# A change to a kernel

A Trainium2 kernel in raw Bass. Each change is traced through the code before it is run; then its result is given, and at the end why.

## The inputs

From the reference program:

~~~python
kernel_name = 'mk_macaron_d1_jaxref_r8_41a1f5'
~~~

The reference program's inputs, by name, type and shape:

~~~text
L0_attn_hidden_states: float32 [2, 512, 256]
L0_attn_Wq: float32 [256, 2048]
L0_attn_Wk: float32 [256, 2048]
L0_attn_Wv: float32 [256, 2048]
L0_attn_conv_q: float32 [4, 1, 2048]
L0_attn_conv_k: float32 [4, 1, 2048]
L0_attn_conv_v: float32 [4, 1, 2048]
L0_attn_Wb: float32 [256, 16]
L0_attn_Wfa: float32 [256, 128]
L0_attn_Wfb: float32 [128, 2048]
L0_attn_Wga: float32 [256, 128]
L0_attn_Wgb: float32 [128, 2048]
L0_attn_A_log: float32 [1, 1, 16, 1]
L0_attn_dt_bias: float32 [2048]
L0_attn_rms_scale: float32 [128]
L0_attn_Wo: float32 [2048, 256]
L0_ffn_W_base: float32 [256, 256]
L0_ffn_b_base: float32 [256]
L0_ffn_A_s: float32 [256, 16]
L0_ffn_B_s: float32 [16, 256]
L0_ffn_A_r: float32 [6, 256, 16]
L0_ffn_B_r: float32 [6, 16, 256]
L0_ffn_W_router: float32 [256, 6]
L0_ffn_b_router: float32 [6]
~~~

## The kernel

This version passes the check below. Parts that the changes do not touch are left out, as marked.

~~~python
from contextlib import ExitStack
import numpy as np
import concourse.bass as bass
from concourse import mybir
ALU = mybir.AluOpType
ACT = mybir.ActivationFunctionType
F32 = mybir.dt.float32
U8 = mybir.dt.uint8
AX = mybir.AxisListType
ds = bass.ds
P = 128
B, S, HID = 2, 512, 256
H, D = 16, 128
TAPS = 4
E, R, TOP = 6, 16, 2
T = B * S
C = 64
NCH = S // C
KT = HID // P
G = 4
NG = H // G
UN = G * P
HU = UN // 2
LEVELS = [1 << l for l in range(C.bit_length() - 1)]
NL = len(LEVELS)
# ... lines 26 to 28 left out
SCALE = float(D) ** -0.5
SOFT_MAX = 40.0
RW = (1 + E) * R
NROW = RW + 1
# ... lines 33 to 39 stand in the diff
        def sb(name, shape):
# ... lines 41 to 49 stand in the diff
        region = sb("region", [P, 10 * UN])
        def part(k, n=1):
            return region[:, k * UN:(k + n) * UN]
        rows1 = part(0)[:, 0:P]
        rows2 = part(0)[:, P:2 * P]
        junk = part(1, 4).rearrange("p (c d) -> p c d", c=NCH)
        sq = part(0, 2).rearrange("p (a s) -> p a s", a=2)
        rr = part(2, 2).rearrange("p (a s) -> p a s", a=2)
        zc = part(4)
        sp = part(5)
        PADW = TAPS - 1 + S
        pad = region[:, 6 * UN:6 * UN + 2 * PADW].rearrange("p (a s) -> p a s", a=2)
        rs, us, osq, og = (part(k) for k in range(4))
# ... lines 63 to 70 stand in the diff
        negA = sb("negA", [P, H])
        gchan = sb("gchan", [P, DT + 1, G])
        gnegA = sb("gnegA", [P, G])
        w_a = sb("w_a", [P, KT, RW + E])
        w_b = sb("w_b", [NROW, HID])
        w_base = sb("w_base", [P, KT, HID])
        brow = sb("brow", [1, E])
        x = sb("x", [P, NCH, HID])
        gate = sb("gate", [P, NCH, G * D])
        flat_gate = gate[:, :, :].rearrange("p c d -> p (c d)")
        hn = flat_gate[:, 0:NCH * HID].rearrange("p (c d) -> p c d", c=NCH)
# ... lines 82 to 91 left out
        gaT = sb("gaT", [P, NCH, B, C])
        beta16 = sb("beta16", [H, T])
        btok = sb("btok", [P, NCH, H])
        gw = sb("gw", [P, 3, KT, G * D])
        gfb = sb("gfb", [P, G * D])
        ggb = sb("ggb", [P, G * D])
        gwo = sb("gwo", [P, G, HID])
        gsel = sb("gsel", [H, G])
        qkv = sb("qkv", [P, 3, G, B, S])
# ... lines 101 to 119 stand in the diff
        eps_sum = sb("eps_sum", [P, G])
        in_x, in_small, in_ffn, in_low, in_group, in_wo, stored = sems("in_x in_small in_ffn in_low in_group in_wo stored")
        const_ready, ident_ready, pool_chain, dve_chain, act_chain = sems("const_ready ident_ready pool_chain dve_chain act_chain")
        rows_done, chan_ready, nega_ready = sems("rows_done chan_ready nega_ready")
        ln_centred, ln_rstd, ln_ready, ln_tr, hT_act, hT_dve = sems("ln_centred ln_rstd ln_ready ln_tr hT_act hT_dve")
        f_low, f_sub, f_exp, f_hw, f_hwT, f_hwTs, f_out, x_ready = sems("f_low f_sub f_exp f_hw f_hwT f_hwTs f_out x_ready")
        low_done, low_copied, beta_done, beta_exp, beta_ready, beta_turned, beta_copied = sems("low_done low_copied beta_done beta_exp beta_ready beta_turned beta_copied")
        pe_free, dve_free, act_free, pool_free = sems("pe_free dve_free act_free pool_free")
        gprep, wos_ready, state_zero = sems("gprep wos_ready state_zero")
        q_done, k_done, v_done, f_done, b_done, n_done = sems("q_done k_done v_done f_done b_done n_done")
        sq_ready, z_ready, z_exp, z_ln, sp_ready, dec_ready = sems(
# ... lines 131 to 146 stand in the diff
            return [ap[b].rearrange("(c i) d -> i c d", i=C) for b in range(B)]
        def chunk(buf, c):
            return buf[:, :, :, ds(c * C, C)]
        def gbi(ap):
            return ap.rearrange("p (g b i) -> p g b i", g=G, b=B)
        def gd(ap):
            return ap.rearrange("p (g d) -> p g d", g=G)
        def half(ap, h, upper):
            if len(ap.shape) == 3:
                return ap.rearrange("p a (n t) -> p a n t", t=2 * h)[:, :, :, upper * h:upper * h + h]
            return ap.rearrange("p (n t) -> p n t", t=2 * h)[:, :, upper * h:upper * h + h]
        def blocks(ap, h):
# ... lines 159 to 164 stand in the diff
        N_SMALL = 6
        N_LOW = 3
        N_GROUP = 5
        @block.sync
        def _(eng):
            for b in range(B):
                eng.dma_start(x[b * C:(b + 1) * C, :, :], by_batch(a["x"])[b]).then_inc(in_x, 16)
# ... lines 172 to 199 left out
            def output_weights(g):
                eng.dma_start(gwo[:, :, :],
                              a["Wo"].rearrange("(h p) n -> p h n", p=P)[:, ds(g * G, G), :]).then_inc(in_wo, 16)
# ... lines 203 to 210 left out
            for b in range(B):
                eng.dma_start(by_batch(out)[b], x[b * C:(b + 1) * C, :, :]).then_inc(stored, 16)
# ... lines 213 to 219 left out
        def run_slots(eng, slot, g):
            n0 = g * NCH
# ... lines 222 to 232 left out
        def _(eng):
            eng.memset(ones[:, :], 1.0)
            for i, v in enumerate((EPS_L2, EPS_LN)):
                eng.memset(eps[:, i:i + 1], v)
            eng.memset(mhalf[:, :], -0.5)
            eng.memset(eps_sum[:, :], EPS_RMS * D / (SCALE * SCALE))
            eng.memset(ident[:, :], 0.0).then_inc(pool_chain, 1)
            eng.wait_ge(pool_chain, 1)
# ... lines 241 to 289 stand in the diff
                    for b in range(B):
                        i = g * ITEMS + hh * B + b
                        eng.wait_ge(v_taps, i + 1)
                        for tap in range(TAPS - 1):
                            shift = TAPS - 1 - tap
                            o = qkv[:, 2, hh, b, shift:]
# ... lines 296 to 302 stand in the diff
        def _(eng):
            chain = [0]
# ... lines 305 to 308 left out
            def layer_norm(f):
                for k in range(2):
                    i = slice(k * HALF, (k + 1) * HALF)
# ... lines 312 to 316 left out
                    eng.activation(st[:, 4, i], st[:, 3, i], ACT.Exp, scale=-0.5).then_inc(ln_rstd, 1)
                for i in range(2):
                    eng.wait_ge(ln_tr, 4 * f + 2 * i + 1)
                    eng.activation(*move_hT(f, 0, i), ACT.Copy).then_inc(hT_act, 1)
            def feed_forward(j):
                eng.wait_ge(f_sub, j + 1)
                eng.activation(gt[:, :, :], lg[:, :, :], ACT.Exp).then_inc(f_exp, 1)
                for i in range(2):
                    eng.wait_ge(f_hwT, 2 * j + i + 1)
                    eng.activation(hwT[:, i * HALF:(i + 1) * HALF, :].rearrange("p c t -> p (c t)"),
                                   bank[6 + i][0:NROW, :], ACT.Copy).then_inc(f_hwTs, 1)
# ... lines 328 to 331 left out
            eng.activation(negA[:, :], negA[:, :], ACT.Copy, scale=-1.0).then_inc(nega_ready, 1)
# ... lines 333 to 335 left out
            for b in range(B):
                eng.wait_ge(low_done, b + 1)
                eng.activation(faT[:, b * S:(b + 1) * S], bank[4 + b][:, :], ACT.Copy).then_inc(low_copied, 1)
            for b in range(B):
                eng.wait_ge(low_done, B + b + 1)
                eng.activation(gaT[:, :, b, :], bank[6 + b][:, :].rearrange("p (c i) -> p c i", i=C),
                               ACT.Copy).then_inc(low_copied, 1)
            eng.wait_ge(beta_done, 1)
            eng.activation(btok[:, :, :].rearrange("p c h -> p (c h)"), bank[2][:, 0:NCH * H], ACT.Exp,
# ... lines 345 to 351 stand in the diff
                i = g * ITEMS + j
                eng.wait_ge(q_done, i + 1)
# ... lines 354 to 358 left out
                for t in range(2):
# ... lines 360 to 364 left out
                    eng.activation(rr[:, t], rr[:, t], ACT.Exp, scale=-0.5).then_inc(r_ready, 1)
# ... lines 366 to 370 left out
                for tap in range(TAPS):
                    o = vtap[tap] if tap < TAPS - 1 else qkv[:, 2, hh, b, :]
                    last = eng.activation(o, bank[2][:, :], ACT.Copy, scale=gchan[:, 2 * TAPS + tap, hh:hh + 1])
# ... lines 374 to 378 left out
                    eng.wait_ge(dec_ready, i)
                eng.activation(sp, zc, ACT.Ln, bias=1.0).then_inc(z_ln, 1)
# ... lines 381 to 413 stand in the diff
                    eng.activation(osq, bank[5][:, :], ACT.Square).then_inc(osq_ready, 1)
# ... lines 415 to 433 stand in the diff
            with eng.Fori(0, NG) as g:
                n0 = g * NCH
# ... lines 436 to 440 left out
                decays(g * ITEMS + ITEMS - 1, G - 1, B - 1)
                eng.preload_act_table_set(SILU_TANH)
# ... lines 443 to 449 stand in the diff
            layer_norm(2)
            feed_forward(1)
        @block.tensor
        def _(eng):
            def layer_norm(f):
                for i in range(2):
                    eng.wait_ge(ln_ready, 2 * f + i + 1)
                    for kt in range(KT):
                        for c in range(HALF):
# ... lines 459 to 463 left out
            def feed_forward(j):
# ... lines 465 to 484 left out
                for c in range(NCH):
                    o = bank[c // 2][:, (c % 2) * HID:(c % 2 + 1) * HID]
                    if c % HALF == 0:
                        eng.wait_ge(f_hwTs, 2 * j + c // HALF + 1)
# ... lines 489 to 495 left out
            eng.transpose(bank[5][:, 0:nrow2], rows2[0:nrow2, :], ident[0:nrow2, 0:nrow2]).then_inc(rows_done, 1)
# ... lines 497 to 520 left out
            eng.wait_ge(beta_copied, 2)
            eng.wait_ge(const_ready, 1)
            eng.drain().then_inc(pe_free, 1)
            def project(g, hh, b):
# ... lines 525 to 537 left out
                for t in range(2):
# ... lines 539 to 541 left out
                    eng.matmul(bank[5 + t][:, :], ones[:, :], sq[:, t], start=True, stop=True).then_inc(n_done, 1)
# ... lines 543 to 545 left out
                eng.matmul(bank[3][:, :], gfb[:, cols], faT[:, toks], start=True, stop=True).then_inc(f_done, 1)
            def level_products(n, p, l):
# ... lines 548 to 559 stand in the diff
                    last = eng.matmul(unit(bank[6], u), gsel[:, u:u + 1].broadcast_to((H, P)),
                                      beta16[:, ds(c * P, P)],
# ... lines 562 to 614 stand in the diff
                            if gc >= 2:
                                eng.wait_ge(gated, NCH * g + gc - 1)
                            eng.matmul(bank[GATE_BANKS[gc % 2]][:, :], gaT[:, gc].rearrange("p b i -> p (b i)"), ggb[:, :],
# ... lines 618 to 688 stand in the diff
                if step:
# ... lines 690 to 717 stand in the diff
                if following:
                    level_products(n + 1, q, 0)
                if step and scan:
                    eng.wait_ge(x_added, n)
            with eng.Fori(0, NG) as g:
# ... lines 723 to 727 left out
                        project(g, hh, b)
# ... lines 729 to 738 stand in the diff
                eng.drain().then_inc(pe_free, 1)
# ... lines 740 to 742 left out
        def _(eng):
# ... lines 744 to 748 left out
            def layer_norm(f):
                tiles = [slice(i * HALF, (i + 1) * HALF) for i in range(2)]
                for i in tiles:
                    link(eng.tensor_reduce(st[:, 0, i], x[:, i, :], AX.X, ALU.add))
                    link(eng.tensor_scalar(st[:, 1, i], st[:, 0, i], 1.0 / HID, None, ALU.mult))
                    eng.tensor_tensor(hn[:, i], x[:, i, :], spread(st[:, 1, i], HID), ALU.subtract).then_inc(ln_centred, 1)
                for k, i in enumerate(tiles):
                    eng.wait_ge(ln_rstd, 2 * f + k + 1)
                    eng.tensor_tensor(hn[:, i], hn[:, i], spread(st[:, 4, i], HID), ALU.mult).then_inc(ln_ready, 1)
# ... lines 758 to 760 left out
            def feed_forward(j):
# ... lines 762 to 768 left out
                eng.tensor_tensor(lg[:, :, :], lg[:, :, :], spread(sm[:, 0], E), ALU.subtract).then_inc(f_sub, 1)
# ... lines 770 to 806 left out
            eng.tensor_copy(rmsc[:, :], bank[5][:, nrow2:nrow2 + 1]).then_inc(chan_ready, 1)
# ... lines 808 to 811 left out
            eng.reciprocal(btok[:, :, :], btok[:, :, :]).then_inc(beta_ready, 1)
# ... lines 813 to 815 left out
            eng.drain().then_inc(dve_free, 1)
            def item(g, hh, b):
# ... lines 818 to 832 left out
                for t in range(2):
# ... lines 834 to 836 left out
                    eng.tensor_tensor(pad[:, t, TAPS - 1:], bank[t][:, :], rr[:, t], ALU.mult).then_inc(normed, 1)
# ... lines 838 to 842 left out
                eng.tensor_scalar(zc, bank[3][:, :], bias, SOFT_MAX, ALU.add, ALU.min).then_inc(z_ready, 1)
# ... lines 844 to 846 left out
                eng.scalar_tensor_tensor(out=sp, in0=bank[3][:, :], scalar=bias, in1=sp,
                                         op0=ALU.add, op1=ALU.max).then_inc(sp_ready, 1)
                conv(3)
            def decays(n, p, l):
                h = LEVELS[l]
# ... lines 852 to 860 stand in the diff
                eng.tensor_tensor(half(ks[:, p], h, 0), half(ks[:, p], h, 0), spread(upper, h), ALU.mult)
# ... lines 862 to 880 stand in the diff
                    decays(n, p, l)
                def keep(l):
# ... lines 883 to 935 stand in the diff
                    inverse(5)
# ... lines 937 to 943 stand in the diff
            with eng.Fori(0, NG) as g:
                barrier(eng, dve_free, g)
                heads = ds(g * G, G)
# ... lines 947 to 949 left out
                eng.tensor_copy(gsel[:, :], ident[0:H, heads]).then_inc(gprep, 1)
                eng.memset(state[:, :, :], 0.0).then_inc(state_ready, 1)
                eng.wait_ge(gprep, g + 1)
                for hh in range(G):
# ... lines 954 to 960 stand in the diff
                run_slots(eng, slot, g)
                eng.drain().then_inc(dve_free, 1)
# ... lines 963 to 985 left out
~~~

## The check

Each version is built for the chip and then run in the instruction-level simulator with its race detector on. The run must end, and the outputs must be finite and agree with the reference within bounds. A version can fail by a data race, a semaphore race, a deadlock, NaN or inf, wrong values, a read of memory that it has not written, or a refusal by the build. The simulator fills memory that was never written with NaN and refuses most reads of bytes that still belong to an earlier tile. The race detector takes semaphore waits and drains, with what follows from them, as order. Queue order serves between TensorE's matmuls and transposes, except in the row-tile case below; on another engine it does not order a compute instruction's write after an earlier compute instruction's read, whatever the distance. It also counts as data races, when nothing orders them, two engines on one PSUM bank and 32-partition quadrant, reads included; two matmuls from different row tiles of one tiling mode into one bank and quadrant; and two Pool instructions in which different Q7 cores both read or both write the same 16 partitions, the cores being counted from each operand's start partition. A wait on an engine's compute instruction covers its earlier compute instructions. Most reads of SBUF or PSUM bytes last written under another tensor's name are refused, padding included.

## Change 1, to the kernel above

~~~diff
--- before.py
+++ after.py
@@ -33,7 +33,10 @@
 DT = 3 * TAPS
 ITEMS = G * B
 HALF = NCH // 2
-GATE_BANKS = (4, 6)
+GATE_BANKS = (5, 7)
+UC = G * C
+HC = UC // 2
+TT0, NMAT0, AQ0 = 0, 1, NL + 1
 def build(nc, a, out):
     ctx = ExitStack()
     with ctx:
@@ -41,9 +44,10 @@
             return ctx.enter_context(nc.sbuf_tensor(name, shape, F32))
         def sems(names):
             return [ctx.enter_context(nc.semaphore(x)) for x in names.split()]
-        bank = [ctx.enter_context(nc.psum_tensor(f"bank{i}", [P, 512], F32)) for i in range(8)]
+        psum = ctx.enter_context(nc.psum_tensor("psum", [P, 8, 512], F32))
+        bank = [psum[:, i] for i in range(8)]
         ident = sb("ident", [P, P])
-        ident4 = ident[:, :].rearrange("p (o i) -> p o i", o=1).broadcast_to((P, G, P))
+        id64 = sb("id64", [P, UC])
         ones = sb("ones", [P, P])
         masks = ctx.enter_context(nc.sbuf_tensor("masks", [P, NL, HU], U8))
         eps = sb("eps", [P, 2])
@@ -63,8 +67,8 @@
         oT = osq
         sdec = part(4, 2).rearrange("p (b s) -> p b s", b=B)
         kst = part(6)
-        vb = part(7)
-        tmat = part(8)
+        vs = part(7)
+        tmat = part(8)[:, 0:UC]
         es = part(9)
         chan = sb("chan", [P, DT + 1, H])
         rmsc = sb("rmsc", [P, 1])
@@ -101,19 +105,19 @@
         flat_q = qkv[:, 0].rearrange("p g b s -> p (g b s)")
         wfa, wga = (flat_q[:, i * KT * D:(i + 1) * KT * D].rearrange("p (k r) -> p k r", k=KT) for i in range(2))
         wbeta = flat_q[:, 2 * KT * D:2 * KT * D + KT * H].rearrange("p (k r) -> p k r", k=KT)
-        fmasks = qkv[:, 1].rearrange("p g b s -> p (g b s)")[:, 0:NL * HU].rearrange("p (l n) -> p l n", l=NL)
+        fmasks = qkv[:, 1].rearrange("p g b s -> p (g b s)")[:, 0:NL * C].rearrange("p (l n) -> p l n", l=NL)
         dec = sb("dec", [P, G, B, S])
         kq = sb("kq", [P, 2, 2, UN])
         vtap = [kq[:, 0, 0], kq[:, 0, 1], kq[:, 1, 0]]
         ks = sb("ks", [P, 2, UN])
-        qs = sb("qs", [P, UN])
-        vs = qs
+        kraw = sb("kraw", [P, 2, UN])
         tots = [es] + [sb(f"tot{h}", [P, UN // h])[:, :] for h in LEVELS[1:]]
         gamma = sb("gamma", [P, 2, UN // C])
-        nmat = sb("nmat", [P, NL, UN])
-        fmat = sb("fmat", [P, NL - 1, UN])
-        tt = sb("tt", [P, 2, UN])
-        aq = sb("aq", [P, 2, UN])
+        pairs = sb("pairs", [P, NL + 3, UC])
+        tt = pairs[:, TT0:TT0 + 2]
+        nmat = pairs[:, NMAT0:NMAT0 + NL]
+        aq = pairs[:, AQ0:AQ0 + 2]
+        fmat = sb("fmat", [P, NL - 1, UC])
         state = sb("state", [P, B, UN])
         ssq = sb("ssq", [P, 3, G])
         mhalf = sb("mhalf", [P, G])
@@ -131,16 +135,16 @@
             "sq_ready z_ready z_exp z_ln sp_ready dec_ready")
         n_ln, r_ready, normed, conv_chain, conved, v_taps, v_chain, gate_done, gated = sems(
             "n_ln r_ready normed conv_chain conved v_taps v_chain gate_done gated")
-        kb_ready, es_ready, ks_ready, qs_ready, vs_ready, qk_ready, kq_ready = sems(
-            "kb_ready es_ready ks_ready qs_ready vs_ready qk_ready kq_ready")
-        diag_done, diag_ready, level_done, updated, n_ready, aq_ready = sems(
-            "diag_done diag_ready level_done updated n_ready aq_ready")
-        y_done, f_ready, tm_done, tm_ready, tt_done, tt_ready, tt0_ready = sems("y_done f_ready tm_done tm_ready tt_done tt_ready tt0_ready")
-        vt_done, vb_ready, kst_done, kst_ready = sems("vt_done vb_ready kst_done kst_ready")
+        kb_ready, es_ready, kraw_ready, qraw_ready, vs_ready, kq_ready = sems(
+            "kb_ready es_ready kraw_ready qraw_ready vs_ready kq_ready")
+        diag_done, diag_ready, level_done, updated, n_ready = sems("diag_done diag_ready level_done updated n_ready")
+        t0_done, ti_ready = sems("t0_done ti_ready")
+        y_done, f_ready, tm_done, tm_ready, tt_done, tt_ready = sems("y_done f_ready tm_done tm_ready tt_done tt_ready")
+        vt_done, kst_done, kst_ready = sems("vt_done kst_done kst_ready")
         r_done, rs_ready, u_done, us_ready, o_done = sems("r_done rs_ready u_done us_ready o_done")
         sdec_ready, s_done, state_ready = sems("sdec_ready s_done state_ready")
-        osq_ready, ssq_ready, rms_chain, og_ready, on_ready = sems(
-            "osq_ready ssq_ready rms_chain og_ready on_ready")
+        osq_ready, ssq_ready, rms_chain, rms_ready, og_ready, on_ready = sems(
+            "osq_ready ssq_ready rms_chain rms_ready og_ready on_ready")
         ot_done, ot_ready, wo_done, x_added = sems("ot_done ot_ready wo_done x_added")
         block = ctx.enter_context(nc.Block())
         def by_batch(ap):
@@ -159,6 +163,14 @@
             return ap.rearrange("p (n t) -> p n t", t=h)
         def unit(ap, u):
             return ap[:, u * P:(u + 1) * P]
+        def rows(b):
+            return slice(b * C, (b + 1) * C)
+        def cell(ap, b, u):
+            return ap[b * C:(b + 1) * C, u * C:(u + 1) * C]
+        def tokens(b, u):
+            return slice(u * P + b * C, u * P + (b + 1) * C)
+        def pair(first, second):
+            return pairs[:, first:second + 1:second - first]
         def spread(ap, n):
             return ap.rearrange("p (m o) -> p m o", o=1).broadcast_to((ap.shape[0], ap.shape[1], n))
         N_FFN = 8 + KT - 1
@@ -241,49 +253,44 @@
             eng.affine_select(out=ident[:, :], in_=ident[:, :], compare_op=ALU.not_equal, fill=1.0,
                               base=0, pattern=[[-1, P]], channel_multiplier=1).then_inc(ident_ready, 1)
             eng.memset(fmasks, 1.0)
-            eng.memset(nmat[:, :, :], 0.0).then_inc(pool_chain, 1)
+            eng.memset(pairs[:, :, :], 0.0).then_inc(pool_chain, 1)
             eng.wait_ge(pool_chain, 2)
+            for b in range(B):
+                eng.tensor_copy(
+                    id64[rows(b), :].rearrange("p (u i) -> p u i", u=G),
+                    ident[rows(b), rows(b)].rearrange("p (o i) -> p o i", o=1).broadcast_to((C, G, C))).then_inc(pool_chain, 1)
+                eng.wait_ge(pool_chain, 3 + b)
             def level_mask(l, base, step, mult):
                 h = LEVELS[l]
-                v = fmasks[:, l, :].rearrange("p (u n t) -> p u n t", u=G, t=h)
+                v = fmasks[:, l, :].rearrange("p (n t) -> p n t", t=h)
                 return eng.affine_select(out=v, in_=v, compare_op=ALU.is_ge, fill=0.0, base=base,
-                                         pattern=[[0, G], [step, P // (2 * h)], [0, h]], channel_multiplier=mult)
+                                         pattern=[[step, P // (2 * h)], [0, h]], channel_multiplier=mult)
             for l, h in enumerate(LEVELS):
                 last = level_mask(l, 0, -2 * h, 1)
             last.then_inc(pool_chain, 1)
-            eng.wait_ge(pool_chain, 3)
+            eng.wait_ge(pool_chain, 5)
             for l, h in enumerate(LEVELS):
                 level_mask(l, h - 1, 2 * h, -1)
             for l in range(1, NL):
-                last = eng.tensor_copy(gd(fmat[:, l - 1]), ident4)
+                last = eng.tensor_copy(fmat[:, l - 1], id64[:, :])
             last.then_inc(pool_chain, 1)
-            eng.wait_ge(pool_chain, 4)
-            eng.tensor_copy(masks[:, :, :], fmasks).then_inc(const_ready, 1)
+            eng.wait_ge(pool_chain, 6)
+            for b in range(B):
+                for l in range(NL):
+                    last = eng.tensor_copy(
+                        masks[rows(b), l, :].rearrange("p (r i) -> p r i", i=C // 2),
+                        fmasks[rows(b), l, b * C // 2:(b + 1) * C // 2].rearrange(
+                            "p (o i) -> p o i", o=1).broadcast_to((C, 2 * G, C // 2)))
+                last.then_inc(pool_chain, 1)
+                eng.wait_ge(pool_chain, 7 + b)
+            eng.drain().then_inc(const_ready, 1)
             eng.drain().then_inc(pool_free, 1)
             def slot(g, n, c, p, step=True, scan=True, following=True):
-                m, q = n - 1, 1 - p
-                if step:
-                    eng.wait_ge(n_ready, NL * n + 1)
-                    eng.tensor_tensor(gd(tt[:, p]), ident4, gd(nmat[:, 0]), ALU.subtract).then_inc(tt0_ready, 1)
-                if scan:
-                    eng.wait_ge(state_ready, B * m + g + 1)
-                    eng.wait_ge(updated, NL * n)
-                    for b in range(B):
-                        decay = gamma[:, q].rearrange("p (g b) -> p b g", b=B)[:, b, :]
-                        eng.tensor_tensor(gd(sdec[:, b]), gd(state[:, b]), spread(decay, D), ALU.mult).then_inc(sdec_ready, 1)
+                if scan:
                     eng.wait_ge(ssq_ready, n)
                     eng.tensor_tensor(ssq[:, 1], ssq[:, 0], eps_sum[:, :], ALU.add).then_inc(rms_chain, 1)
-                    eng.wait_ge(rms_chain, 2 * n - 1)
-                    eng.tensor_tensor(ssq[:, 2], ssq[:, 1], mhalf[:, :], ALU.pow).then_inc(rms_chain, 1)
-                    eng.wait_ge(rms_chain, 2 * n)
-                    eng.wait_ge(og_ready, n)
-                    eng.tensor_tensor(gd(og), gd(og), spread(ssq[:, 2, :], D), ALU.mult).then_inc(on_ready, 1)
-                if following:
-                    head(n + 1, q)
-            def head(n, p):
-                eng.wait_ge(ks_ready, n + 1)
-                eng.wait_ge(qs_ready, n + 1)
-                eng.tensor_tensor(kq[:, p, 1], ks[:, p], qs[:, :], ALU.mult).then_inc(qk_ready, 1)
+                    eng.wait_ge(rms_chain, n)
+                    eng.tensor_tensor(ssq[:, 2], ssq[:, 1], mhalf[:, :], ALU.pow).then_inc(rms_ready, 1)
             with eng.Fori(0, NG) as g:
                 barrier(eng, pool_free, g)
                 for hh in range(G):
@@ -296,7 +303,6 @@
                             if tap:
                                 eng.wait_ge(v_chain, (TAPS - 1) * i + tap)
                             eng.tensor_tensor(o, o, vtap[tap][:, 0:S - shift], ALU.add).then_inc(v_chain, 1)
-                head(g * NCH, 0)
                 run_slots(eng, slot, g)
                 eng.drain().then_inc(pool_free, 1)
         @block.scalar
@@ -345,7 +351,8 @@
                            scale=-1.0).then_inc(beta_exp, 1)
             for i in range(2):
                 eng.wait_ge(beta_turned, i + 1)
-                eng.activation(beta16[:, i * HALF * P:(i + 1) * HALF * P], bank[i][0:H, :], ACT.Copy).then_inc(beta_copied, 1)
+                eng.activation(beta16[:, i * HALF * P:(i + 1) * HALF * P], bank[i][0:H, :], ACT.Copy,
+                               scale=-1.0).then_inc(beta_copied, 1)
             eng.drain().then_inc(act_free, 1)
             def item(g, hh, b):
                 j = hh * B + b
@@ -381,33 +388,54 @@
             def decays(i, hh, b):
                 eng.wait_ge(sp_ready, i + 1)
                 eng.activation(dec[:, hh, b], sp, ACT.Exp, scale=gnegA[:, hh:hh + 1]).then_inc(dec_ready, 1)
-            def head(n, c, p):
-                eng.activation(gbi(ks[:, p]), chunk(qkv[:, 1], c), ACT.Silu).then_inc(ks_ready, 1)
-                eng.activation(gbi(qs[:, :]), chunk(qkv[:, 0], c), ACT.Silu).then_inc(qs_ready, 1)
+            def head(n, c):
+                eng.activation(gbi(kraw[:, 0]), chunk(qkv[:, 1], c), ACT.Silu).then_inc(kraw_ready, 1)
+                eng.activation(gbi(kraw[:, 1]), chunk(qkv[:, 0], c), ACT.Silu).then_inc(qraw_ready, 1)
                 eng.activation(gbi(es), chunk(dec, c), ACT.Copy).then_inc(es_ready, 1)
+            def fill_tt(p):
+                eng.activation(tt[:, p], id64[:, :], ACT.Copy).then_inc(ti_ready, 1)
             def slot(g, n, c, p, step=True, scan=True, following=True):
                 m, q = n - 1, 1 - p
                 def inverse(l):
                     h = LEVELS[l]
                     if l < NL - 1:
                         eng.wait_ge(tm_done, (NL - 2) * n + l)
-                        eng.activation(half(tmat, h, 0), blocks(bank[3][:, 0:HU], h), ACT.Copy).then_inc(tm_ready, 1)
+                        eng.activation(half(tmat, h, 0), blocks(bank[3][:, 0:HC], h), ACT.Copy).then_inc(tm_ready, 1)
                     eng.wait_ge(tt_done, (NL - 1) * n + l)
-                    eng.activation(half(tt[:, p], h, 1), blocks(bank[2][:, HU:UN], h), ACT.Copy).then_inc(tt_ready, 1)
+                    eng.activation(half(tt[:, p], h, 1), blocks(bank[2][:, UC + HC:2 * UC], h), ACT.Copy).then_inc(
+                        tt_ready, 2 if l == 1 else 1)
                 def gates(*chunks):
                     if not scan:
                         for gc in chunks:
                             eng.wait_ge(gate_done, NCH * g + gc + 1)
                             eng.activation(gate[:, gc], bank[GATE_BANKS[gc % 2]][:, :], ACT.Tanh, scale=0.5).then_inc(gated, 1)
-                if step:
-                    eng.wait_ge(kq_ready, n + 1)
-                    eng.activation(gbi(vs[:, :]), chunk(qkv[:, 2], c), ACT.Silu).then_inc(vs_ready, 1)
-                if scan:
+                def decay_state(b):
+                    for u in range(G):
+                        last = eng.activation(unit(sdec[:, b], u), unit(state[:, b], u), ACT.Copy,
+                                              scale=gamma[:, q, u * B + b:u * B + b + 1])
+                    last.then_inc(sdec_ready, 1)
+                if scan:
+                    eng.wait_ge(state_ready, B * m + g + 1)
+                    eng.wait_ge(updated, NL * n)
+                    decay_state(0)
+                    eng.wait_ge(r_done, n)
+                    eng.activation(rs, bank[4][:, :], ACT.Copy).then_inc(rs_ready, 1)
+                if step:
+                    eng.wait_ge(t0_done, n + 1)
+                    eng.activation(tmat, bank[2][:, 0:UC], ACT.Copy).then_inc(tm_ready, 2)
+                if scan:
+                    decay_state(1)
                     eng.wait_ge(u_done, n)
                     eng.activation(us, bank[4][:, :], ACT.Copy).then_inc(us_ready, 1)
+                if step:
+                    if scan:
+                        eng.wait_ge(vt_done, n)
+                    eng.activation(gbi(vs), chunk(qkv[:, 2], c), ACT.Silu).then_inc(vs_ready, 1)
                 gates(0, 1)
                 if step:
                     inverse(1)
+                if following:
+                    fill_tt(q)
                 gates(2, 3)
                 if scan:
                     eng.wait_ge(o_done, n)
@@ -415,19 +443,27 @@
                 if step:
                     inverse(2)
                 if following:
-                    eng.wait_ge(vt_done, n + 1)
+                    eng.wait_ge(kq_ready, n + 1)
+                    eng.wait_ge(diag_done, n + 1)
                     eng.wait_ge(updated, NL * n + 1)
-                    head(n + 1, c + 1, q)
+                    head(n + 1, c + 1)
                 gates(4)
                 if step:
                     inverse(3)
                 gates(5, 6)
                 if scan:
+                    eng.wait_ge(rms_ready, n)
+                    eng.wait_ge(og_ready, n)
+                    for u in range(G):
+                        last = eng.activation(unit(og, u), unit(og, u), ACT.Copy, scale=ssq[:, 2, u:u + 1])
+                    last.then_inc(on_ready, 1)
+                gates(7)
+                if step:
+                    inverse(4)
+                if scan:
                     eng.wait_ge(ot_done, n)
                     eng.activation(oT, bank[7][:, :], ACT.Copy).then_inc(ot_ready, 1)
-                gates(7)
-                if step:
-                    inverse(4)
+                if step:
                     eng.wait_ge(kst_done, n + 1)
                     eng.activation(kst, bank[7][:, :], ACT.Copy).then_inc(kst_ready, 1)
                     inverse(5)
@@ -443,7 +479,8 @@
                 eng.wait_ge(conved, 2 * ITEMS * g + 2 * ITEMS)
                 eng.wait_ge(v_chain, (TAPS - 1) * ITEMS * g + (TAPS - 1) * ITEMS)
                 eng.wait_ge(dec_ready, ITEMS * g + ITEMS)
-                head(n0, 0, 0)
+                head(n0, 0)
+                fill_tt(0)
                 run_slots(eng, slot, g)
                 eng.preload_act_table_set(LN_EXP)
                 eng.drain().then_inc(act_free, 1)
@@ -548,12 +585,14 @@
                 h = LEVELS[l]
                 if l == 0:
                     eng.wait_ge(kq_ready, n + 1)
+                    eng.wait_ge(kb_ready, n + 1)
                 else:
                     eng.wait_ge(updated, NL * n + l)
-                o = bank[l % 2][:, :].rearrange("p (a u t) -> p a u t", a=2, u=G)
+                o = bank[l % 2][:, 0:UC].rearrange("p (a u n t) -> p a u n t", a=2, u=G, t=h)
                 for u in range(G):
-                    last = eng.matmul(o[:, :, u, :].rearrange("p a (n t) -> p a n t", t=h), unit(ks[:, p], u),
-                                      half(kq[:, p, :, u * P:(u + 1) * P], h, 1), start=True, stop=True)
+                    for b in range(B):
+                        last = eng.matmul(o[rows(b), :, u], ks[:, p, tokens(b, u)],
+                                          half(kq[:, p, :, tokens(b, u)], h, 1), start=True, stop=True)
                 last.then_inc(level_done, 1)
             def head_beta(c):
                 for u in range(G):
@@ -562,53 +601,55 @@
                                       start=True, stop=True)
                 last.then_inc(b_done, 1)
             def head_diagonal(n, p):
-                eng.wait_ge(qk_ready, n + 1)
+                eng.wait_ge(kb_ready, n + 1)
+                eng.wait_ge(qraw_ready, n + 1)
                 for u in range(G):
-                    last = eng.matmul(bank[5][:, u:u + 1], unit(kq[:, p, 1], u), ones[:, 0:1], start=True, stop=True)
+                    for b in range(B):
+                        last = eng.matmul(cell(bank[1][:, UC:2 * UC], b, u), ks[:, p, tokens(b, u)],
+                                          kraw[:, 1, tokens(b, u)], start=True, stop=True)
                 last.then_inc(diag_done, 1)
             def slot(g, n, c, p, step=True, scan=True, following=True):
                 m, q = n - 1, 1 - p
                 def level(l):
                     level_products(n, p, l)
+                def invert_pairs():
+                    eng.wait_ge(const_ready, 1)
+                    eng.wait_ge(n_ready, NL * n + 1)
+                    for u in range(G):
+                        for b in range(B):
+                            last = eng.matmul(cell(bank[2][:, 0:UC], b, u), cell(tt[:, p], b, u), id64[rows(b), 0:C],
+                                              start=True, stop=True)
+                    last.then_inc(t0_done, 1)
                 def inverse_y(l):
                     h = LEVELS[l]
+                    eng.wait_ge(const_ready, 1)
                     eng.wait_ge(n_ready, NL * n + l + 1)
-                    if l == 1:
-                        eng.wait_ge(f_ready, NL * n + 1)
-                    elif l:
-                        eng.wait_ge(tm_ready, (NL - 2) * n + l - 1)
-                        eng.wait_ge(tt_ready, (NL - 1) * n + l - 1)
-                    elif scan:
-                        eng.wait_ge(tt_ready, (NL - 1) * n)
-                    for u in range(G):
-                        if l == 0:
-                            last = eng.transpose(unit(bank[2], u), unit(nmat[:, 0], u), ident[:, :])
-                        else:
-                            last = eng.matmul(bank[2][:, u * C:(u + 1) * C].rearrange("p (n t) -> p n t", t=h),
-                                              unit(nmat[:, l], u), half(unit(tmat, u), h, 0), start=True, stop=True)
+                    eng.wait_ge(tm_ready, NL * n + l + 1)
+                    o = bank[2][:, UC:UC + HC].rearrange("p (u n t) -> p u n t", u=G, t=h)
+                    for u in range(G):
+                        for b in range(B):
+                            last = eng.matmul(o[rows(b), u], cell(nmat[:, l], b, u), half(cell(tmat, b, u), h, 0),
+                                              start=True, stop=True)
                     last.then_inc(y_done, 1)
                 def inverse_t(l):
                     h = LEVELS[l]
+                    eng.wait_ge(const_ready, 1)
                     eng.wait_ge(f_ready, NL * n + l + 1)
-                    if l == 1:
-                        eng.wait_ge(tt0_ready, n + 1)
-                    else:
-                        eng.wait_ge(tt_ready, (NL - 1) * n + l - 1)
+                    if l > 1:
+                        eng.wait_ge(tt_ready, NL * n + l)
                     if l < NL - 1:
+                        o = bank[3][:, 0:HC].rearrange("p (u n t) -> p u n t", u=G, t=h)
                         for u in range(G):
-                            last = eng.matmul(bank[3][:, u * C:(u + 1) * C].rearrange("p (n t) -> p n t", t=h),
-                                              unit(tt[:, p], u), half(unit(fmat[:, l - 1], u), h, 0), start=True, stop=True)
+                            for b in range(B):
+                                last = eng.matmul(o[rows(b), u], cell(tt[:, p], b, u), half(cell(fmat[:, l - 1], b, u), h, 0),
+                                                  start=True, stop=True)
                         last.then_inc(tm_done, 1)
-                    for u in range(G):
-                        last = eng.matmul(bank[2][:, HU + u * C:HU + (u + 1) * C].rearrange("p (n t) -> p n t", t=h),
-                                          unit(fmat[:, l - 1], u), half(unit(tt[:, p], u), h, 1), start=True, stop=True)
+                    o = bank[2][:, UC + HC:2 * UC].rearrange("p (u n t) -> p u n t", u=G, t=h)
+                    for u in range(G):
+                        for b in range(B):
+                            last = eng.matmul(o[rows(b), u], cell(fmat[:, l - 1], b, u), half(cell(tt[:, p], b, u), h, 1),
+                                              start=True, stop=True)
                     last.then_inc(tt_done, 1)
-                def state_add(b):
-                    rows = slice(b * C, (b + 1) * C)
-                    for u in range(G):
-                        last = eng.matmul(unit(bank[6], u), unit(kst, u)[rows, :], unit(us, u)[rows, :],
-                                          start=True, stop=True)
-                    last.then_inc(s_done, 1)
                 def gates(*chunks):
                     if not scan:
                         for gc in chunks:
@@ -618,71 +659,76 @@
                                        start=True, stop=True).then_inc(gate_done, 1)
                 if scan:
                     eng.wait_ge(state_ready, B * m + g + 1)
-                    for b in range(B):
-                        for u in range(G):
-                            last = eng.matmul(unit(bank[4], u)[b * C:(b + 1) * C, :],
-                                              kq[:, q, 0, u * P + b * C:u * P + (b + 1) * C],
-                                              unit(state[:, b], u), start=True, stop=True)
+                    eng.wait_ge(updated, NL * n)
+                    for u in range(G):
+                        for b in range(B):
+                            last = eng.matmul(unit(bank[4], u)[rows(b), :], kq[:, q, 0, tokens(b, u)], unit(state[:, b], u),
+                                              start=False, stop=True, skip_group_check=True)
                     last.then_inc(r_done, 1)
                 if step:
                     level(1)
-                    inverse_y(0)
+                    invert_pairs()
                 gates(0, 1)
                 if scan:
-                    if step:
-                        eng.wait_ge(diag_ready, n + 1)
-                    for b in range(B):
-                        for u in range(G):
-                            eng.matmul(unit(bank[5], u)[b * C:(b + 1) * C, :],
-                                       kq[:, q, 1, u * P + b * C:u * P + (b + 1) * C],
-                                       unit(state[:, b], u), start=(u == 0), stop=False, skip_group_check=True)
+                    for u in range(G):
+                        for b in range(B):
+                            eng.matmul(unit(bank[5], u)[rows(b), :], kq[:, q, 1, tokens(b, u)], unit(state[:, b], u),
+                                       start=(u == 0), stop=False, skip_group_check=True)
                 if step:
                     level(2)
+                if scan:
+                    eng.wait_ge(const_ready, 1)
+                    eng.wait_ge(rs_ready, n)
+                    eng.wait_ge(tt_ready, NL * n)
+                    for u in range(G):
+                        for b in range(B):
+                            last = eng.matmul(unit(bank[4], u)[rows(b), :], cell(tt[:, q], b, u), unit(rs, u)[rows(b), :],
+                                              start=True, stop=True)
+                    last.then_inc(u_done, 1)
+                if step:
                     inverse_y(1)
-                if scan:
-                    eng.wait_ge(rs_ready, n)
-                    eng.wait_ge(tt_ready, (NL - 1) * n)
-                    for u in range(G):
-                        last = eng.matmul(unit(bank[4], u), unit(tt[:, q], u), unit(rs, u), start=True, stop=True)
-                    last.then_inc(u_done, 1)
                 gates(2)
                 if step:
+                    level(3)
                     inverse_t(1)
-                    level(3)
                 gates(3)
                 if scan:
+                    eng.wait_ge(const_ready, 1)
                     eng.wait_ge(us_ready, n)
-                    eng.wait_ge(aq_ready, NL * n)
-                    for u in range(G):
-                        last = eng.matmul(unit(bank[5], u), unit(aq[:, q], u), unit(us, u), start=False, stop=True,
-                                          skip_group_check=True)
+                    eng.wait_ge(n_ready, NL * n)
+                    for u in range(G):
+                        for b in range(B):
+                            last = eng.matmul(unit(bank[5], u)[rows(b), :], cell(aq[:, q], b, u), unit(us, u)[rows(b), :],
+                                              start=False, stop=True, skip_group_check=True)
                     last.then_inc(o_done, 1)
                 if step:
                     inverse_y(2)
                 gates(4)
                 if scan:
                     eng.wait_ge(kst_ready, n)
-                    state_add(0)
-                if step:
+                    for u in range(G):
+                        for b in range(B):
+                            last = eng.matmul(unit(bank[6 + b], u), unit(kst, u)[rows(b), :], unit(us, u)[rows(b), :],
+                                              start=True, stop=True)
+                    last.then_inc(s_done, 1)
+                if step:
+                    eng.wait_ge(vs_ready, n + 1)
+                    for u in range(G):
+                        for b in range(B):
+                            last = eng.matmul(unit(bank[4], u)[rows(b), :], vs[:, tokens(b, u)], ident[:, :],
+                                              start=(u == 0), stop=False, skip_group_check=True)
+                    last.then_inc(vt_done, 1)
+                    level(4)
                     inverse_t(2)
-                    level(4)
-                    eng.wait_ge(vs_ready, n + 1)
-                    for u in range(G):
-                        last = eng.transpose(unit(bank[7], u), unit(vs, u), ident[:, :])
-                    last.then_inc(vt_done, 1)
                     inverse_y(3)
                 gates(5)
-                if scan:
-                    eng.wait_ge(state_ready, B * m + g + 2)
-                    state_add(1)
-                if step:
+                if step:
+                    level(5)
                     inverse_t(3)
-                    level(5)
                 gates(6)
-                if step:
-                    eng.wait_ge(vb_ready, n + 1)
                 if scan:
                     eng.wait_ge(on_ready, n)
+                    eng.wait_ge(state_ready, B * n + g + 1)
                     for u in range(G):
                         last = eng.transpose(unit(bank[7], u), unit(og, u), ident[:, :])
                     last.then_inc(ot_done, 1)
@@ -690,28 +736,27 @@
                     inverse_y(4)
                 gates(7)
                 if following:
-                    eng.wait_ge(state_ready, B * n + g + 1)
-                    if not scan:
-                        eng.wait_ge(gated, NCH * g + NCH)
+                    if scan:
+                        eng.wait_ge(state_ready, B * n + g + 1)
                     head_beta(c + 1)
                 if step:
                     inverse_t(4)
                     eng.wait_ge(updated, NL * n + NL)
-                if scan:
-                    eng.wait_ge(ot_ready, n)
-                if step:
+                    if scan:
+                        eng.wait_ge(ot_ready, n)
+                    else:
+                        eng.wait_ge(gated, NCH * g + NCH)
                     for u in range(G):
                         last = eng.transpose(unit(bank[7], u), unit(ks[:, p], u), ident[:, :])
                     last.then_inc(kst_done, 1)
                 if following:
-                    if scan:
-                        eng.wait_ge(og_ready, n)
                     head_diagonal(n + 1, q)
                 if step:
                     inverse_y(5)
                 if scan:
-                    for u in range(G):
-                        last = eng.matmul(bank[4][:, 0:HID], unit(oT, u), gwo[:, u, :], start=(u == 0), stop=(u == G - 1))
+                    eng.wait_ge(ot_ready, n)
+                    for u in range(G):
+                        last = eng.matmul(bank[3][:, HC:HC + HID], unit(oT, u), gwo[:, u, :], start=(u == 0), stop=(u == G - 1))
                     last.then_inc(wo_done, 1)
                 if step:
                     inverse_t(5)
@@ -729,10 +774,10 @@
                 last_item = ITEMS * g + ITEMS
                 eng.wait_ge(n_ln, 2 * last_item)
                 head_beta(0)
-                head_diagonal(g * NCH, 0)
                 eng.wait_ge(normed, 2 * last_item)
                 eng.wait_ge(v_taps, last_item)
                 eng.wait_ge(sp_ready, last_item)
+                head_diagonal(g * NCH, 0)
                 level_products(g * NCH, 0, 0)
                 eng.wait_ge(wos_ready, g + 1)
                 run_slots(eng, slot, g)
@@ -852,9 +897,10 @@
                 lower, upper = (tots[l].rearrange("p (n t) -> p n t", t=2)[:, :, i] for i in range(2))
                 nb = HU // h
                 if l:
-                    eng.wait_ge(aq_ready, NL * n + l)
+                    eng.wait_ge(n_ready, NL * n + l)
                 else:
                     eng.wait_ge(diag_ready, n + 1)
+                    eng.wait_ge(ti_ready, n + 1)
                 eng.wait_ge(level_done, NL * n + l + 1)
                 eng.tensor_tensor(half(kq[:, p], h, 1), half(kq[:, p], h, 1),
                                   lower.rearrange("p (a n o) -> p a n o", a=1, o=1).broadcast_to((P, 2, nb, h)), ALU.mult)
@@ -862,19 +908,23 @@
                 eng.tensor_tensor(tots[l + 1] if l < NL - 1 else gamma[:, p], lower, upper, ALU.mult).then_inc(updated, 1)
             def keep_pairs(n, p, l):
                 h = LEVELS[l]
-                mask = blocks(masks[:, l], h)
-                eng.copy_predicated(half(nmat[:, l], h, 1), mask, blocks(bank[l % 2][:, 0:HU], h)).then_inc(n_ready, 1)
-                eng.copy_predicated(half(aq[:, p], h, 1), mask, blocks(bank[l % 2][:, HU:UN], h)).then_inc(aq_ready, 1)
+                if l == 0:
+                    o = pair(TT0 + p, AQ0 + p)
+                else:
+                    o = pair(NMAT0 + l, AQ0 + p)
+                mask = masks[:, l].rearrange("p (a n t) -> p a n t", a=2, t=h)
+                eng.copy_predicated(half(o, h, 1), mask,
+                                    bank[l % 2][:, 0:UC].rearrange("p (a n t) -> p a n t", a=2, t=h)).then_inc(n_ready, 1)
             def head(n, p):
+                eng.wait_ge(kraw_ready, n + 1)
+                eng.wait_ge(qraw_ready, n + 1)
+                eng.wait_ge(es_ready, n + 1)
+                eng.tensor_tensor(kq[:, p], kraw[:, :, :], es.rearrange("p (o i) -> p o i", o=1).broadcast_to((P, 2, UN)),
+                                  ALU.mult).then_inc(kq_ready, 1)
                 eng.wait_ge(b_done, n + 1)
-                eng.wait_ge(ks_ready, n + 1)
-                eng.tensor_tensor(kq[:, p, 0], ks[:, p], bank[6][:, :], ALU.mult).then_inc(kb_ready, 1)
+                eng.tensor_tensor(ks[:, p], kraw[:, 0], bank[6][:, :], ALU.mult).then_inc(kb_ready, 1)
                 eng.wait_ge(diag_done, n + 1)
-                eng.wait_ge(es_ready, n + 1)
-                eng.tensor_tensor(kq[:, p, 1], qs[:, :], es, ALU.mult)
-                eng.wait_ge(kb_ready, n + 1)
-                eng.tensor_tensor(kq[:, p, 0], kq[:, p, 0], es, ALU.mult).then_inc(kq_ready, 1)
-                eng.tensor_tensor(gd(aq[:, p]), ident4, spread(bank[5][:, 0:G], P), ALU.mult).then_inc(diag_ready, 1)
+                eng.tensor_tensor(aq[:, p], id64[:, :], bank[1][:, UC:2 * UC], ALU.mult).then_inc(diag_ready, 1)
             def slot(g, n, c, p, step=True, scan=True, following=True):
                 m, q = n - 1, 1 - p
                 def level(l):
@@ -883,53 +933,35 @@
                     keep_pairs(n, p, l)
                 def inverse(l):
                     h = LEVELS[l]
-                    eng.wait_ge(y_done, NL * n + l + 1)
-                    if l == 0:
-                        eng.tensor_tensor(gd(tmat), ident4, gd(bank[2][:, :]), ALU.subtract).then_inc(f_ready, 1)
-                    else:
-                        lower = [v.rearrange("p u (n t) -> p u n t", t=2 * h)[:, :, :, 0:h] for v in (gd(fmat[:, l - 1]), ident4)]
-                        eng.tensor_tensor(lower[0], lower[1],
-                                          bank[2][:, 0:HU].rearrange("p (u n t) -> p u n t", u=G, t=h),
-                                          ALU.subtract).then_inc(f_ready, 1)
-                def add_state(b):
-                    eng.wait_ge(sdec_ready, B * m + b + 1)
-                    eng.wait_ge(s_done, B * m + b + 1)
-                    eng.tensor_tensor(state[:, b], sdec[:, b], bank[6][:, :], ALU.add).then_inc(state_ready, 1)
-                if scan:
-                    eng.wait_ge(r_done, n)
-                    eng.wait_ge(vb_ready, n)
-                    eng.tensor_tensor(rs, vb, bank[4][:, :], ALU.subtract).then_inc(rs_ready, 1)
+                    eng.wait_ge(y_done, (NL - 1) * n + l)
+                    lower = [half(v, h, 0) for v in (fmat[:, l - 1], id64[:, :])]
+                    eng.tensor_tensor(lower[0], lower[1], blocks(bank[2][:, UC:UC + HC], h), ALU.add).then_inc(
+                        f_ready, 2 if l == 1 else 1)
                 if step:
                     level(1)
-                    inverse(0)
                     keep(1)
                     level(2)
+                    keep(2)
                     inverse(1)
-                    keep(2)
-                if step:
                     level(3)
+                    keep(3)
                     inverse(2)
-                    keep(3)
-                if scan:
-                    add_state(0)
+                if scan:
+                    eng.wait_ge(sdec_ready, B * n)
+                    eng.wait_ge(s_done, n)
+                    for b in range(B):
+                        eng.tensor_tensor(state[:, b], sdec[:, b], bank[6 + b][:, :], ALU.add).then_inc(state_ready, 1)
                     eng.wait_ge(osq_ready, n)
                     eng.tensor_reduce(ssq[:, 0], gd(osq), AX.X, ALU.add).then_inc(ssq_ready, 1)
                     eng.scalar_tensor_tensor(out=og, in0=gate[:, ds(c - 1, 1), :].rearrange("p a d -> p (a d)"),
                                              scalar=1.0, in1=bank[5][:, :], op0=ALU.add, op1=ALU.mult).then_inc(og_ready, 1)
                 if step:
                     level(4)
-                    eng.wait_ge(vt_done, n + 1)
-                    eng.tensor_tensor(gd(vb), gd(bank[7][:, :]),
-                                      spread(btok[:, ds(c, 1), ds(g * G, G)].rearrange("p a h -> p (a h)"), D),
-                                      ALU.mult).then_inc(vb_ready, 1)
+                    keep(4)
                     inverse(3)
-                    keep(4)
-                if scan:
-                    add_state(1)
-                if step:
                     level(5)
+                    keep(5)
                     inverse(4)
-                    keep(5)
                 if following:
                     head(n + 1, q)
                 if step:
@@ -937,7 +969,7 @@
                 if scan:
                     eng.wait_ge(wo_done, n)
                     v = x[:, ds(c - 1, 1), :].rearrange("p a d -> p (a d)")
-                    eng.tensor_tensor(v, v, bank[4][:, 0:HID], ALU.add).then_inc(x_added, 1)
+                    eng.tensor_tensor(v, v, bank[3][:, HC:HC + HID], ALU.add).then_inc(x_added, 1)
                 if following:
                     decays(n + 1, q, 0)
                     keep_pairs(n + 1, q, 0)
@@ -954,7 +986,7 @@
                     for b in range(B):
                         item(g, hh, b)
                 eng.wait_ge(in_wo, 16 * g + 16)
-                eng.tensor_scalar(gwo[:, :, :], gwo[:, :, :], rmsc[:, :], 0.5 * float(D) ** 0.5, ALU.mult, ALU.mult).then_inc(wos_ready, 1)
+                eng.tensor_scalar(gwo[:, :, :], gwo[:, :, :], rmsc[:, :], -0.5 * float(D) ** 0.5, ALU.mult, ALU.mult).then_inc(wos_ready, 1)
                 head(g * NCH, 0)
                 decays(g * NCH, 0, 0)
                 keep_pairs(g * NCH, 0, 0)
~~~

### Trace

1. Hunks in order.
- Constants: `GATE_BANKS = (5, 7)`, UC = 256, HC = 128, TT0/NMAT0/AQ0 = 0/1/7 (NL = 6).
- One `psum` tensor, `bank[i]` slices of it; `id64` replaces `ident4`.
- `vs` moves to part 7, `tmat` shrinks to 256 columns; `fmasks` is NL*C wide.
- `kraw` replaces `qs`; `pairs` [P, 9, 256] holds tt, nmat and aq.
- Semaphores renamed or removed: `tm_ready`, `tt_ready`, `f_ready` now count 6 per slot.
- Helpers `rows`, `cell`, `tokens`, `pair`.
- Pool: builds id64 and masks, keeps only two rms operations.
- ACT: beta negated, `fill_tt`, `decay_state`, rs and tmat copies, og scaling.
- PE: 64x64 cells; v transposed into bank 4 and r added there; s in banks 6 and 7; wo in bank 3; diagonal in bank 1.
- DVE: one `copy_predicated` per level, ADD instead of subtract, state added once; gwo scaled by -0.5.

2. Pool setup. Counts on `pool_chain`: ident 1, pairs 2, id64 3 and 4, first selects 5, fmat 6, masks 7 and 8. Waits 2, 3+b, 5, 6, 7+b match. The b = 1 copies start at partition 64, so Q7 core 0 serves partitions 64-79, unlike full-height operations. The waits 3, 4, 7 and 8 and the drain stand on both sides of those copies, which closes the core question. Masks: 8 x 32 = 256 columns per row, and `fmasks[rows(b), l, 32b:32b+32]` fits the 64-wide buffer.

3. `pair` slices. Level 0, p = 1: `pairs[:, 1:9:7]` gives 1 and 8, which are tt[1] and aq[1]. Level 5, p = 0: `6:8:1` gives 6 and 7; p = 1: `6:9:2` gives 6 and 8. nmat[0] aliases tt[1], but the changed lines use only nmat levels 1 to 5. Shapes for h = 4: output [P, 2, 32, 4], mask 256 = 2 x 32 x 4, bank 0:256 the same. Closed.

4. Signs. ks = -beta k and kq[0] = k·es. State holds -S, so r = v + k·state is v - kS; nmat is negated, so fmat = id64 + y; o is negated, and gwo by -0.5 undoes it. Closed.

5. Bank 4 accumulation. v is written with `start=(u == 0)` per row half. The Trainium skill's PSUM page states that such a matmul clears the bits of the bank on the quadrants written, so later u overwrite and set their columns. r with `start=False` then adds. Between v (slot n) and r (slot n+1) nothing else in the printed code writes bank 4, since wo is now in bank 3. u overwrites only after `rs_ready`; v overwrites only after `us_ready`. Closed.

6. Row tiles. Cells b = 0 and b = 1 use row tiles 0 and 64 but write partitions 0-63 and 64-127, different quadrants. The state products have 128 output partitions, hence `bank[6 + b]`: two banks. Bank 5 goes from 128-row to 64-row products, with `us_ready` between, which follows `u_done`, a later PE instruction than the first products. Closed.

7. Banks 1 and 3. Diagonal(n+1) into bank 1 waits `kb_ready`, which DVE raises after `keep(5)`, the last bank 1 reader. wo into bank 3 follows `inverse_y(5)`, which waits `tm_ready` 6n+6, the sixth increment (2+1+1+1+1), so ACT's bank 3 reads are over. The next tm write follows `x_added`. Closed.

8. Bank 2 within a slot. It holds t0 in 0:256, y in 256:384, tt in 384:512, all on all four quadrants. Does y(2) wait until ACT has copied tt of level 1? Trace n = 0, the first slot, scan false:
- PE `inverse_t(1)` writes bank 3 (`tm_done` 1) and bank 2 (`tt_done` 1).
- ACT `inverse(1)` first waits `tm_done` 1 and copies bank 3 with `tm_ready` going 2 to 3; only then does it wait `tt_done` 1 and run `eng.activation(half(tt[:, p], h, 1), blocks(bank[2][:, UC + HC:2 * UC], h), ...)`, raising `tt_ready` to 2.
- PE `inverse_y(2)` waits `n_ready` 3 and `eng.wait_ge(tm_ready, NL * n + l + 1)`, which is 3. It then writes bank 2 columns 256:384.
`tm_ready` 3 is raised by the ACT instruction before the bank 2 read; it says nothing about a later ACT instruction. `n_ready` 3 comes from DVE `keep(2)`, which waits on PE's `level_done` and not on this copy. `gates(3)` between them waits `gated` 2, raised before `inverse(1)`; gates(2, 3) on ACT come after the copy, but PE needs no later `gated` before y(2). The removed line was `eng.wait_ge(tt_ready, (NL - 1) * n + l - 1)` in `inverse_y`; the surviving `tt_ready` wait is in `inverse_t(2)`, after y(2).

9. `gates(4)` stands after y(2) on PE, so its `gated` wait of 3 cannot help either. In scan slots the additional waits before y(2) are `us_ready` (raised before `inverse(1)`) and `n_ready` 6n. So ACT's read and PE's write meet unordered on bank 2, quadrants 0-3. The PSUM page lists disjoint columns of one bank and quadrant as a collision too.

10. Same bank across slots. `invert_pairs` in slot n waits `n_ready` 6n+1; before it come `state_ready`, `updated` 6n and 6n+1. ACT's `inverse(5)` copy of slot n-1 raises `tt_ready` 6n, which PE first awaits at u, after `invert_pairs`. DVE's `decays(n, ., 0)` waits `ti_ready`, raised by `fill_tt` earlier in slot n-1, so no path leads from that copy. The deleted `elif scan: eng.wait_ge(tt_ready, (NL - 1) * n)` was this edge. A second unordered pair.

11. Remaining places. `fill_tt(q)` overwrites tt[q] after ACT waited `u_done`. kraw is rewritten after `kq_ready` and `diag_done`, and the diagonal waits `kb_ready`. Deadlock: PE issues level(3) before `inverse_t(1)`, and DVE does level(3) before `inverse(2)`; ACT's head waits `kq_ready` and `diag_done` of the current chunk, already met. No cycle appears.

12. Weighing. Nothing printed suggests a refusal, a cycle or a sign error. The missing `tt_ready` order in `inverse_y(2)`, first slot, is met first, then levels 3 to 5, then `invert_pairs` in the next slot. The lack of order holds on every schedule, whatever the real timing. The forecast is a data race on PSUM bank 2 between ScalarE's read and TensorE's write.

Verdict before the run: it fails with a data race (chance of passing: 6 in 100).

### Result

The version failed with a data race.

~~~text
PsumBankConflict: PSUM bank conflict (core 0): Activation READ(psum) and the earlier PE WRITE(psum) both use PSUM bank 2, partitions 0-31, and nothing orders them: the earlier instruction is PE instruction #297 and engine Activation is only synchronized with PE instructions through #289.
Prior Instruction I-1692 :  PE Matmult out=[dt.float32@psum_set+1376:[[4096, 64], [1, 32]]] in=[dt.float32@region_set+4288:[[5120, 64], [8, 8], [1, 4]], dt.float32@pairs_set+960:[[2304, 64], [1, 64]]] start_tensor_calc=True stop_tensor_calc=True tile_size=(64, 64) tile_position=(0, 0) 
Current Instruction I-754 : ACT Activation out=[dt.float32@pairs_set+2:[[2304, 128], [4, 64], [1, 2]]] in=[dt.float32@psum_set+1408:[[4096, 128], [1, 128]], 0, 1, 0] func=ActivationFunctionType.Copy  update:S[tt_ready]+=2
~~~

## Trying a fix

Step 8 found it: Matmult I-1692, PE #297 at psum+1376, is `inverse_y(2)`; Activation I-754 at psum+1408 is `inverse(1)`'s copy; PE #289 is the synchronized limit. Each later `inverse_y(l)` needs `tt_ready` 6n+l. Step 10's `invert_pairs` needs 6n.

~~~diff
--- before.py
+++ after.py
@@ -614,4 +614,5 @@
                     level_products(n, p, l)
                 def invert_pairs():
+                    eng.wait_ge(tt_ready, NL * n)
                     eng.wait_ge(const_ready, 1)
                     eng.wait_ge(n_ready, NL * n + 1)
@@ -626,4 +627,6 @@
                     eng.wait_ge(n_ready, NL * n + l + 1)
                     eng.wait_ge(tm_ready, NL * n + l + 1)
+                    if l > 1:
+                        eng.wait_ge(tt_ready, NL * n + l)
                     o = bank[2][:, UC:UC + HC].rearrange("p (u n t) -> p u n t", u=G, t=h)
                     for u in range(G):
~~~

`tt_ready` rises by 2 at level 1 and by 1 at levels 2 to 5, so 6n+l is exactly the copy of level l-1, and 6n closes the previous slot. PE has already issued each awaited product, and the gate and output work that ScalarE does first, so no cycle is expected. Level 1 is excluded because 6n+1 would need its own later copy. The remaining risk is a second fault hidden in the large change, such as wrong values. Chance of passing: 85 in 100.

The patched version passed the check.

The run confirms that the reported pair is ordered and nothing else fails; no chip ran it. The patch cures the fault. It gives up `inverse_y`'s overlap with ScalarE's copy of the level before, and `invert_pairs`' overlap with the last one. Levels 4 and 5 need the added wait only where `scan` is false: in scan slots PE already awaits `on_ready` before `inverse_y(4)` and `ot_ready` before `inverse_y(5)`, and ScalarE raises each after the copy in question. The wait in `invert_pairs` was not tested alone, so no run shows its need. By the printed lines, for levels 2 to 5, copying bank 2 before bank 3 in ScalarE's `inverse` would also serve; it was not tried.

## Why change 1 failed

The rule that decides the case is the check's and the PSUM page's alike: two engines may not be on one bank and quadrant unordered, even at disjoint columns. Before the change, `inverse_y` itself awaited the previous level's tt copy, and in scan slots level 0 awaited the previous slot's last one.

On a chip, overlap in time would raise `PSUM_COLLISION` and give ACT wrong data, by the Trainium skill's PSUM page; that is harm, not run.

The trace in hindsight. Step 8 decided it, and the run reported the pair that it names.

Step 9 is short by some waits: "the additional waits before y(2) are `us_ready`" and `n_ready` 6n. Scan slots also await `state_ready`, `updated`, `rs_ready` and `tt_ready` 6n; all concern earlier events, so the finding stands. Step 7 calls the last rise of `tm_ready` the sixth increment; it is the fifth, and brings the count to six, so its conclusion holds.

Step 10's second pair holds on the printed lines, but no run shows it: the failing run stopped at the first pair, and the patched version orders both. The pass also supports steps 2 to 6 under the simulator. No step leaned on left-out lines for the verdict.

To carry over. When a change drops a wait on one of two semaphores that one engine raises in sequence, check whether the surviving wait is on the earlier one while the later instruction, with nothing else to order it, still accesses the PSUM bank and quadrant about to be written, at any columns.
